# A change to a kernel

A Trainium2 kernel in raw Bass. Each change is traced through the code before it is run; then its result is given, and at the end why.

## The inputs

From the reference program:

~~~python
kernel_name = 'mk_cond_seq_d4_seqx_r4_4664d1'
~~~

The reference program's inputs, by name, type and shape:

~~~text
x: float32 [16, 256, 256]
condB_dt: float32 [16]
itok_B_0_15: int32 [16]
condB_t: float32 [16]
itok_B_34_63: int32 [16]
fside_Bx16xSxS_0: float32 [16, 16, 256, 256]
mask_Bx1xSxS_bk0: bool [16, 1, 256, 256]
L0_cond_A_grid: float32 [2, 256, 256]
L0_cond_B_grid: float32 [3, 256, 256]
L1_cond_down_W: float32 [64, 256]
L1_cond_down_b: float32 [64]
L1_cond_up_W: float32 [256, 64]
L1_cond_up_b: float32 [256]
L1_cond_expert_W: float32 [16, 64, 64]
L1_cond_expert_b: float32 [16, 64]
L1_cond_domain_emb: float32 [16, 64]
L1_cond_ln_gamma: float32 [256]
L1_cond_ln_beta: float32 [256]
L2_cond_W1: float32 [128, 512]
L2_cond_b1: float32 [512]
L2_cond_W2: float32 [512, 512]
L2_cond_b2: float32 [512]
L2_cond_Wsc: float32 [512, 256]
L2_cond_bsc: float32 [256]
L2_cond_Wsh: float32 [512, 256]
L2_cond_bsh: float32 [256]
L2_cond_gamma: float32 [256, 256]
L2_cond_beta: float32 [256, 256]
L2_cond_W_in: float32 [256, 256]
L2_cond_b_in: float32 [256]
L2_cond_W_out: float32 [256, 256]
L2_cond_b_out: float32 [256]
L3_cond_W_ada: float32 [256, 512]
L3_cond_b_ada: float32 [512]
L3_cond_Wq: float32 [256, 256]
L3_cond_bq: float32 [256]
L3_cond_Wk: float32 [256, 256]
L3_cond_bk: float32 [256]
L3_cond_Wv: float32 [256, 256]
L3_cond_bv: float32 [256]
L3_cond_Wo: float32 [256, 256]
L3_cond_bo: float32 [256]
L3_cond_W1: float32 [256, 1024]
L3_cond_b1: float32 [1024]
L3_cond_W2: float32 [1024, 256]
L3_cond_b2: float32 [256]
L3_cond_g2: float32 [256]
L3_cond_beta2: float32 [256]
~~~

## The kernel

This version passes the check below. Parts that the changes do not touch are left out, as marked.

~~~python
from contextlib import ExitStack
import numpy as np
import concourse.bass as bass
from concourse import mybir
ALU = mybir.AluOpType
ACT = mybir.ActivationFunctionType
# ... lines 7 to 12 stand in the diff
B, S, D = 16, 256, 256
PAIRS = B // 2
H, DH = 16, 16
A, E = 64, 16
EROW = 32
FF = 1024
FB = FF // P
C4 = 512
NC = 8
# ... lines 22 to 25 left out
BATCH = 4
TILE = 32
# ... lines 28 to 31 left out
LEAD = 1
HEADS = 2 * H
Q_PART = [2, 1, 0, 1, 0, 0]
# ... lines 35 to 37 left out
STACK = len(Q_PART) * DH
# ... lines 39 to 42 left out
(C_SCALE, C_SHIFT, C_ONESC, C_SHIFT3) = (0, 2, 4, 6)
LAG_T, LAG_V = 2, 3
SLOTS = HEADS
# ... lines 46 to 88 stand in the diff
GROUPS = HEADS // GROUP
BATCHES = HEADS // BATCH
ORDER = [0, 2, 4, 6, 1, 3, 5, 7]
PR = 2
SIG = 1.702
WARM = {"begin": 50, ("w_in", 0): 8}
def wait_alone(eng, sem, value):
    eng.wait_ge(sem, value)
    eng.nop(nofuse=True)
def window(ap, offset, dims):
    first = list(ap.ap[0])
    return bass.AP(ap.tensor, ap.offset + offset, [first] + [list(d) for d in dims])
def adapter_to_attention_kernel(nc, i, out):
    with ExitStack() as keep:
        def sb(name, shape, dt=F32):
            return keep.enter_context(nc.sbuf_tensor(name, shape, dt))
        def sem(name):
            return keep.enter_context(nc.semaphore(name))
# ... lines 107 to 118 left out
        upT = sb("upT", [P, 2, D])
        gammaT = sb("gammaT", [P, 2, S])
# ... lines 121 to 134 stand in the diff
        x4_flat = x4[:, :, :].rearrange("p c n -> p (c n)")
        rows_dram = nc.dram_tensor("rows_dram", [B, 2 * D], F32, kind="Internal").ap()
# ... lines 137 to 141 left out
        cb = sb("cb", [P, NC])
# ... lines 143 to 155 left out
        h1, h2 = (x4_flat[:, n:n + 4 * TILE].rearrange("p (m b) -> p m b", m=4) for n in (688, 816))
        edg = x4_flat[:, 560:624].rearrange("p (m c e) -> p m c e", m=4, c=2)
        F = sb("F", [P, 4, D])
        bufs = sb("front", [P, 2, 9, 2, D])
        p_a0, p_b0, p_b1, p_b2, p_u, p_w, X1, X3, x1 = ([bufs[:, b, n] for b in range(2)] for n in range(9))
        x1T = p_a0
        hidT = [t[:, 0, 0:P] for t in p_b0]
        expT = [t[:, 1, 0:P] for t in p_b0]
        res1 = p_b1
        xs = p_b2
        x2 = p_u
# ... lines 167 to 169 left out
        x2b = X3
        x3 = x1
        xn3 = p_b1
        qkf = [p_a0, p_b0]
        rest = [p_b2, p_u]
        part_room = [bufs[:, b, 5:8].rearrange("p n t s -> p (n t s)").bitcast(BF16) for b in range(2)]
# ... lines 176 to 186 stand in the diff
        mask_add = sb("mask_add", [P, 4, S], BF16)
        nmax = sb("nmax", [P, HEADS, 2])
        Pr = sb("Pr", [P, PR, 2, S])
        PT = sb("PT", [P, BATCH, 2, S])
        rsum = sb("rsum", [P, GROUPS, 2, GROUP])
# ... lines 192 to 198 stand in the diff
        cond_raw = tanh[:, P:3 * P]
# ... lines 200 to 213 stand in the diff
        gs = sb("gs", [P, 2, 2])
# ... lines 215 to 221 left out
        G, SP_, TP = (keep.enter_context(nc.psum_tensor(n, [P, 2, 512], F32))
                      for n in ("G", "scores_ps", "PT_ps"))
        CP, FP = (keep.enter_context(nc.psum_tensor(n, [P, 512], F32)) for n in ("ctx_ps", "ff_ps"))
# ... lines 225 to 230 stand in the diff
        a_loaded, l0_loaded, adapter_loaded, norm_loaded, film_loaded, qkv_loaded, back_loaded = (
            sem(n) for n in ("a_loaded", "l0_loaded", "adapter_loaded", "norm_loaded",
# ... lines 233 to 235 left out
        h1_mm, h1_ok, h2_mm, h2_ok, cond_mm, cond_ok, eb_mm, eb_ok, sel_mm, sel_ok, sel_stored = (
            sem(n) for n in ("h1_mm", "h1_ok", "h2_mm", "h2_ok", "cond_mm", "cond_ok", "eb_mm", "eb_ok", "sel_mm",
                             "sel_ok", "sel_stored"))
        scaled, ones_set = sem("scaled"), sem("ones_set")
        gA0_in, gB0_in, gB1_in, gA1_in, gB2_in = (sem(f"{n}_in") for n in ("gA0", "gB0", "gB1", "gA1", "gB2"))
        small_loaded, trig_loaded, c1_loaded, c2_loaded, c3_loaded, pad_set, ids_loaded = (
# ... lines 242 to 247 stand in the diff
        bias_loaded = [sem(f"bias_loaded{n}") for n in range(RING)]
        prods = sem("prods")
# ... lines 250 to 253 left out
        x2_ok, x2_tr, win_mm, x2b_ok, wout_mm, xn3_ok, x3_tr, x4T_ok, V_ok = (
            sem(n) for n in ("x2_ok", "x2_tr", "win_mm", "x2b_ok", "wout_mm", "xn3_ok", "x3_tr", "x4T_ok", "V_ok"))
        qkv_mm = [sem(f"{n}_mm") for n in "qkv"]
# ... lines 257 to 265 left out
        score_mm, biased, prob_ok, pt_tr, pt_ok, pv_mm, ctx_ok = (
            sem(n) for n in ("score_mm", "biased", "prob_ok", "pt_tr", "pt_ok", "pv_mm", "ctx_ok"))
        ctx_tr, spread_ok, ctxT_ok, wo_mm, x5_ok, hn_ok, hn_tr, hT_ok = (
            sem(n) for n in ("ctx_tr", "spread_ok", "ctxT_ok", "wo_mm", "x5_ok", "hn_ok", "hn_tr", "hT_ok"))
        x5b_ok, w1_mm, tanh_ok, ff_ok, w2_mm, out_ok = (
            sem(n) for n in ("x5b_ok", "w1_mm", "tanh_ok", "ff_ok", "w2_mm", "out_ok"))
        done = {n: sem(f"{n}_links") for n in ("front", "back")}
# ... lines 273 to 280 left out
        def mat(name):
            return i[name].rearrange("(c p) n -> p c n", p=P)
# ... lines 283 to 289 left out
        def bank(step, j, b, m=0):
            if not ends(j, b):
                return Ft
            return END_W1[m] if step == "w1" else {"ctx": GF[0], "wo": GF[1], "hn": SB[0]}[step]
# ... lines 294 to 330 left out
        def seqs(step, j, n):
            return [b for b in range(2) if slot(step, j, b) == n]
        def once(step, j, n):
            return j == 0 and AT_FIRST[step][0] == n
        def pieces(step, j, n):
            return [(b, m) for b in range(2) for m in range(len(slot(step, j, b))) if slot(step, j, b)[m] == n]
        def later(j):
            return j > 0
# ... lines 339 to 356 left out
        def _(sp):
# ... lines 358 to 362 left out
            def load_mask(j):
                sp.dma_start(mask_raw[:, :, :], mask_in[j]).then_inc(mask_loaded, 16)
            def load_stacks(j, b, g):
# ... lines 366 to 375 stand in the diff
                    for b in range(2):
                        if c == SP_AT["front"][b] and not last:
                            wait_alone(sp, x1_pre, LEAD + 2 * j + b + 1)
# ... lines 379 to 386 stand in the diff
                        load_rows(j, 1)
                    if c == SP_AT["rows"][0] and not last:
                        wait_alone(sp, x4_ok, 2 * (2 * j + 2))
# ... lines 390 to 405 left out
            for dst, name in ((gradT, "gradT"), (lapT, "lapT")):
                sp.dma_start(dst[:, :, :], mat(name)).then_inc(l0_loaded, 16)
# ... lines 408 to 414 stand in the diff
            for dst, name in ((ln_g, "L1_cond_ln_gamma"), (ln_b, "L1_cond_ln_beta")):
                sp.dma_start(dst[:, :], i[name].partition_broadcast(P)).then_inc(norm_loaded, 16)
# ... lines 417 to 427 left out
            sp.wait_ge(sel_stored, 4 * 16)
# ... lines 429 to 444 stand in the diff
            sp.wait_ge(rows_stored, 16)
# ... lines 446 to 451 left out
        def _(pool):
# ... lines 453 to 462 left out
            def front(j, n):
# ... lines 464 to 475 left out
                if once("s_fill", j, n):
                    nc.gpsimd.memset(V[:, :, :, :], 0.0).then_inc(ones_set, 1)
                    nc.gpsimd.tensor_copy(identb[:, :], ident[:, :]).then_inc(identb_ok, 1)
# ... lines 479 to 484 stand in the diff
                    pool.wait_ge(x1_ok, 2 * j + b + 1)
                    nc.gpsimd.tensor_tensor(res1[b], x1[b], bc(up_b[:, :], 2), ALU.add).then_inc(res1_ok, 1)
# ... lines 487 to 508 left out
            def back(j, n):
# ... lines 510 to 516 left out
                for b in seqs("inv5", j, n):
                    inv_std(back_var[:, 2 * b:2 * b + 2, 0], back_rstd[:, 2 * b:2 * b + 2, 0], back_var_ok,
# ... lines 519 to 525 stand in the diff
            def masks(j, n, with_back):
# ... lines 527 to 542 left out
        def _(dve):
# ... lines 544 to 578 left out
            def front(j, n):
# ... lines 580 to 645 left out
                if once("s_condt", j, n):
                    dve.wait_ge(cond_tr, 1)
                    for m in range(NC):
                        one = 1.0 if C_ONESC <= m < C_SHIFT3 else 0.0
# ... lines 650 to 660 stand in the diff
                    if later(j):
# ... lines 662 to 729 left out
                for b in seqs("x3", j, n):
# ... lines 731 to 734 left out
                    row_stats(link, x3[b], stats[:, mine, :], mv[:, mine, :], var[:, b, :], var_ok[b])
                for b in seqs("xn3", j, n):
# ... lines 737 to 742 stand in the diff
# ... lines 743 to 749 left out
                for b in seqs("V", j, n):
                    dve.wait_ge(qkv_mm[2], 2 * j + b + 1)
                    if later(j):
# ... lines 753 to 770 stand in the diff
                    dve.wait_ge(x4_ok, 2 * (2 * j + b + 1))
                    if later(j):
                        dve.wait_ge(stored[b], 16 * j)
                    nc.vector.tensor_tensor(x5[:, half, :], bank("wo", j, b), x4[:, half, :], ALU.add).then_inc(x5_ok, 1)
# ... lines 775 to 777 left out
                for b in seqs("hn", j, n):
# ... lines 779 to 784 stand in the diff
                    nc.vector.scalar_tensor_tensor(out=pair, in0=tanh_at(j, b, m), scalar=1.0, in1=pair,
                                                   op0=ALU.add, op1=ALU.mult).then_inc(ff_ok, 1)
# ... lines 787 to 832 left out
        def _(act):
            def evac(dst, src, done_sem, scale=1.0, b=0.0):
                ins = nc.scalar.activation(dst, src, ACT.Identity, bias=b, scale=scale)
                if done_sem is not None:
                    ins.then_inc(done_sem, 1)
            def front(j, n):
# ... lines 839 to 850 left out
                if once("s_h1", j, n):
                    act.wait_ge(h1_mm, 1)
# ... lines 853 to 867 stand in the diff
                for b in seqs("x1T", j, n):
# ... lines 869 to 880 left out
                for k in range(2):
                    for b in seqs(("y0", "y1")[k], j, n):
# ... lines 883 to 886 left out
                        for c in range(2):
                            ins = nc.scalar.activation(yT[b][:, c, :], src[:, c, :], ACT.Silu,
                                                       bias=cond[:, 2 * j + b, C_SHIFT + c:C_SHIFT + c + 1],
                                                       scale=cond[:, 2 * j + b, C_SCALE + c:C_SCALE + c + 1])
# ... lines 891 to 905 stand in the diff
                        act.dma_start(part_out[w, b], parts[w][b].rearrange("p j (c n) -> p j c n", c=2)
                                      ).then_inc(part_written[b], 16)
            def back(j, n):
# ... lines 909 to 916 stand in the diff
# ... lines 917 to 979 left out
        def _(pe):
# ... lines 981 to 988 left out
            def by_feature(w, xT, b):
                for m in range(2):
                    for c in range(2):
# ... lines 992 to 997 stand in the diff
                        ins = pe.matmul(GF[b][:, t, :], xT[:, c, t * P:(t + 1) * P], w[:, c, :],
                                        start=(c == 0), stop=(c == 1))
                return ins
            def front(j, n):
# ... lines 1002 to 1045 left out
                if once("s_condt", j, n):
                    pe.wait_ge(cond_raw_ok, 1)
# ... lines 1048 to 1053 stand in the diff
                    for m in range(4):
                        ins = pe.transpose(SP_[0:B, 1, m * P:(m + 1) * P], cond[:, :, C_ONESC + m], ident[:, :])
# ... lines 1056 to 1120 left out
                for b in seqs("x3_turn", j, n):
# ... lines 1122 to 1124 left out
                    turned(GF[b], xn3[b]).then_inc(x3_tr, 1)
# ... lines 1126 to 1141 stand in the diff
                        pe.wait_ge(out_ok, LEAD + 2 * j + b)
# ... lines 1143 to 1146 left out
                                               spread[:, (2 * c + t) * P:(2 * c + t + 1) * P], ident[:, :])
# ... lines 1148 to 1156 stand in the diff
                    ins.then_inc(wo_mm, 1)
                for b in seqs("hn_turn", j, n):
                    pe.wait_ge(hn_ok, 2 * j + b + 1)
# ... lines 1160 to 1173 stand in the diff
                        pe.wait_ge(ff_ok, (2 * j + b) * STEPS + piece + 1)
# ... lines 1175 to 1181 left out
                    t, part = divmod(piece, 2)
# ... lines 1183 to 1189 stand in the diff
                    if piece == 3:
                        ins.then_inc(w2_mm, 1)
            def scores(j, h, with_back):
# ... lines 1193 to 1202 left out
                pe.wait_ge(biased, LEAD + j * 2 * HEADS + 2 * max(h - 1, 0))
                pe.matmul(SP_[:, h % 2, :], identb[:, :], mask_add[:, 2 * b:2 * b + 2, :].rearrange("p q k -> p (q k)"),
# ... lines 1205 to 1212 stand in the diff
# ... lines 1213 to 1248 left out
_DIRECT = ['x', 'condB_dt', 'itok_B_0_15', 'condB_t', 'itok_B_34_63', 'fside_Bx16xSxS_0', 'mask_Bx1xSxS_bk0',
# ... lines 1250 to 1252 left out
           'L2_cond_W_in', 'L2_cond_b_in', 'L2_cond_W_out', 'L2_cond_b_out', 'L3_cond_W_ada', 'L3_cond_b_ada',
           'L3_cond_Wq', 'L3_cond_bq', 'L3_cond_Wk', 'L3_cond_bk', 'L3_cond_Wv', 'L3_cond_bv', 'L3_cond_Wo',
           'L3_cond_bo', 'L3_cond_W1', 'L3_cond_b1', 'L3_cond_W2', 'L3_cond_b2', 'L3_cond_g2', 'L3_cond_beta2']
_COLUMNS = ['L2_cond_b1', 'L2_cond_b2', 'L2_cond_bsc', 'L2_cond_bsh', 'L3_cond_b_ada', 'L2_cond_b_in', 'L3_cond_bq',
            'L3_cond_bk', 'L3_cond_g2', 'L3_cond_beta2', 'L3_cond_b1']
def _shape_constants():
    grad, lap = np.zeros((S, S), np.float32), np.zeros((S, S), np.float32)
    for r in range(1, S - 1):
        grad[r, r - 1], grad[r, r + 1] = -0.5, 0.5
# ... lines 1262 to 1303 left out
~~~

## The check

Each version is built for the chip and then run in the instruction-level simulator with its race detector on. The run must end, and the outputs must be finite and agree with the reference within bounds. A version can fail by a data race, a semaphore race, a deadlock, NaN or inf, wrong values, a read of memory that it has not written, or a refusal by the build. The simulator fills memory that was never written with NaN and refuses most reads of bytes that still belong to an earlier tile.

## Change 1, to the kernel above

~~~diff
--- before.py
+++ after.py
@@ -7,6 +7,7 @@
 AXX = mybir.AxisListType.X
 F32 = mybir.dt.float32
 BF16 = mybir.dt.bfloat16
+F32R = mybir.dt.float32r
 I32 = mybir.dt.int32
 U8 = mybir.dt.uint8
 P = 128
@@ -46,43 +47,48 @@
 TICKS = 4
 HEAD_AT = {"scores": 0, "turn_p": 0, "times_v": 0.25, "finish_ctx": 0, "bias_and_max": 0, "copy_pt": 0, "exps": 0,
            "masks": 0}
-AT = {"x4": (27.75, 46.25), "ctx_spread": (19.5, 40.5), "ctx": (19.75, 36.25), "ctx_scale": (19.5, 36.25),
-      "wo": (21.75, 37.25), "x5": (21.5, 38.75), "inv5": (21.75, 47.25), "hn": (22.5, 39.25), "hn_turn": (23.5, 41),
-      "hT": (23, 40.5), "x5b": (30.25, 47.5), "w1": ((25, 26.25, 28, 29.75), (41.75, 42.75, 43, 45.75)),
-      "h1": ((24.75, 26.25, 28.5, 28.75), (41.75, 42, 43.75, 44.75)),
-      "ff": ((26.5, 27, 29, 30.5), (42, 43.5, 44.5, 46)), "w2": ((31.5, 33.25, 34, 35), (46.5, 46.5, 48.5, 51)),
-      "out": (35, 51.25), "store": (36.75, 57.5), "prods_p": (0.5, 18.75), "prods": (0.75, 14), "diffs": (2, 16.5),
-      "edges": (2.75, 16.75), "l0": (4.75, 18.75), "x1": (4.75, 18.25), "relu": (5.25, 18.75),
-      "x1_turn": (6.25, 21.5), "x1T": (6.75, 20), "res1": (13, 20.75), "down": (8.5, 21.75), "hid": (8.25, 20.75),
-      "expert": (9.5, 22), "expT": (8.75, 21.25), "up": (9.75, 23), "xs": (9.75, 22.5), "inv0": (15.5, 29),
-      "x2": (10, 24.75), "stat0": (11.25, 25.75), "avg0": (11.25, 27.75), "var0": (11.5, 27.25),
-      "inv1": (18.25, 29.25), "x2_turn": (12.75, 28.5), "aff0": (12, 28.75), "x2b": (16, 44), "y0": (12, 28.5),
-      "w_in": (14, 30), "z": (14, 31.25), "avg1": (17.25, 32.5), "var1": (17.25, 32), "inv2": (19.25, 34.5),
-      "aff1": (18, 34), "y1": (18.5, 33.75), "w_out": (19, 35.75), "x3": (20, 36.5), "inv3": (20.5, 44.5),
-      "xn3": (22.25, 37), "x3_turn": (23.5, 38), "x4T": (22.5, 37.5), "q": (24.5, 39.5), "qf": (23.5, 39.25),
-      "q_split": (25.5, 40.25), "q_out": (25.25, 42), "k": (25.5, 41), "kf": (25, 40.5), "k_split": (26.75, 41.75),
-      "k_out": (28, 41.75), "v": (28.75, 46), "V": (29, 46.5), "mask": (20, 2)}
-AT_FIRST = {"s_sin": (0.25, 0.25), "s_se": (2.75, 2.75), "s_trig": (3.5, 3.5), "s_onehot": (4, 4),
-            "s_grid": (4.25, 4.25), "s_h1": (5.5, 5.5), "s_h2": (6.5, 6.5), "s_h2t": (6.75, 6.75), "s_sel": (2, 2),
-            "s_cond": (9.25, 9.25), "s_condt": (10.5, 10.5), "s_mask": (24.25, 24.25), "s_rows": (15.25, 15.25),
-            "x4": (28, 46.75), "s_fill": (4.25, 4.25), "s_bq": (7.75, 7.75), "s_w2": (34.25, 34.25),
-            "prods_p": (0.25, 7), "prods": (5.5, 6), "diffs": (5.5, 13), "edges": (5.5, 13.25), "l0": (3.25, 19.5),
-            "x1": (5.75, 18.25), "relu": (3, 11.5), "x1_turn": (3.75, 21), "x1T": (3.75, 13), "res1": (5.75, 21.75),
-            "down": (6.25, 21), "hid": (5.75, 17), "expert": (6.5, 22), "expT": (6.5, 19.5), "up": (8.5, 22),
-            "xs": (6.75, 20.75), "inv0": (10.25, 28.75), "x2": (7.25, 21.75), "stat0": (8, 22), "avg0": (9.25, 25),
-            "var0": (10.25, 24), "inv1": (10.75, 31.5), "x2_turn": (12, 25), "aff0": (11.75, 24.5),
-            "x2b": (13.5, 34.5), "y0": (6.75, 30.5), "w_in": (16, 28.75), "z": (13.25, 27.5), "avg1": (17, 29.5),
-            "var1": (14.75, 30), "inv2": (15.75, 35.75), "aff1": (15, 32), "y1": (6.75, 32), "w_out": (20.5, 34.5),
-            "x3": (18.5, 35), "inv3": (25, 43.5), "xn3": (20.5, 37.75), "x3_turn": (22.5, 38.25), "x4T": (22, 38),
-            "q": (22.5, 40), "qf": (28, 39.75), "q_split": (22.25, 40.25), "q_out": (28, 40.75), "k": (22.5, 40.75),
-            "kf": (28, 40.5), "k_split": (22.25, 41), "k_out": (29, 42.75), "v": (28.5, 43.25), "V": (25.75, 44)}
-AT_LAST = {"ctx_spread": (23.25, 35.25), "ctx": (20.5, 41.25), "ctx_scale": (20.5, 38.5), "wo": (22, 46),
-           "x5": (22, 48.5), "inv5": (33.75, 45), "hn": (23.75, 53), "hn_turn": (24.25, 50.5), "hT": (23.5, 40),
-           "x5b": (37.25, 73), "w1": ((25.75, 26, 27.5, 29.25), (51.75, 54.75, 59.5, 71.5)),
-           "h1": ((24.75, 25.5, 27.25, 29), (47.5, 47.75, 54.25, 54.75)),
-           "ff": ((24.25, 26.5, 29.5, 30.5), (54.5, 54.5, 58.25, 65)),
-           "w2": ((31.25, 37, 47, 48.25), (67, 73.25, 75.75, 77.5)), "out": (55.25, 70), "store": (57, 68.75)}
-SP_AT = {"front": (0, 7), "stacks": (1, 2, 9, 11), "mask": 6, "rows": (12, 3)}
+AT = {"x4": (23.25, 46.25), "ctx_spread": (19.5, 42.5), "ctx": (19.5, 36.5), "ctx_scale": (19.5, 36.5),
+      "wo": (21.75, 37.5), "x5": (21.25, 37.75), "inv5": (20.75, 47.25), "hn": (22.5, 39.25), "hn_turn": (23.5, 41),
+      "hT": (22.5, 40.5), "hT_low": (24.5, 40.75), "x5b": (30.25, 50.5),
+      "w1": ((25, 26.25, 28, 29.75), (41.75, 42.75, 43, 45.75)),
+      "h1": ((24.25, 26.25, 28.5, 28.75), (41.75, 42, 43.75, 44.75)),
+      "ff": ((26.5, 27, 29, 30.25), (42, 43.5, 45.5, 46)), "w2": ((31, 33, 34.75, 35.75), (46.5, 46.5, 48.75, 51)),
+      "out": (35.75, 51.25), "store": (35.75, 63.5), "prods_p": (0, 18.75), "prods": (0.75, 14), "diffs": (2, 16.5),
+      "edges": (2.75, 16.75), "l0": (4.75, 18.75), "x1": (5.25, 18.25), "relu": (5.5, 19.75),
+      "x1_turn": (6.5, 21.25), "x1T": (6.75, 20.25), "res1": (13, 19.5), "down": (8.5, 21.75), "hid": (8.25, 21),
+      "expert": (9.5, 22.25), "expT": (8.75, 21.75), "up": (9.75, 23), "xs": (9.5, 22.5), "inv0": (16, 29),
+      "x2": (10.75, 24.75), "stat0": (11.25, 25.75), "avg0": (12.75, 27.75), "var0": (11.5, 28.75),
+      "inv1": (18.25, 30.5), "x2_turn": (13, 28.5), "aff0": (12.25, 28.75), "x2b": (16.75, 42.5),
+      "y0": (12.25, 28.5), "w_in": (14, 30), "z": (14, 30.5), "avg1": (17, 32.5), "var1": (17.25, 32),
+      "inv2": (19.25, 34.75), "aff1": (18, 34), "y1": (18.5, 34.75), "w_out": (19, 36), "x3": (20.25, 36.5),
+      "inv3": (20.25, 43), "xn3": (22.25, 37.25), "x3_turn": (23.5, 37.5), "x4T": (22.5, 37.75),
+      "x4T_low": (23.25, 38.75), "q": (24.75, 39.75), "qf": (23, 39), "q_split": (25.25, 40.5), "q_out": (25.25, 42),
+      "k": (25.5, 41), "kf": (25, 40.5), "k_split": (26.75, 41), "k_out": (27, 41.75), "v": (27, 46),
+      "V": (29, 47.75), "mask": (23, 0)}
+AT_FIRST = {"s_sin": (0.5, 0.5), "s_se": (5, 5), "s_trig": (4.25, 4.25), "s_onehot": (3.25, 3.25),
+            "s_grid": (1.25, 1.25), "s_h1": (2, 2), "s_h2": (6.5, 6.5), "s_h2t": (6.75, 6.75), "s_sel": (2, 2),
+            "s_cond": (9.25, 9.25), "s_condt": (10.5, 10.5), "s_mask": (25, 25), "s_rows": (17.25, 17.25),
+            "x4": (28.25, 44.75), "s_fill": (10, 10), "s_seq": (12.5, 12.5), "s_row": (16, 16), "s_parts": (14, 14),
+            "s_w1_0": (34.75, 34.75), "s_w1_1": (39, 39), "s_w1_2": (40.75, 40.75), "s_w1_3": (45.25, 45.25),
+            "s_w2": (31.5, 31.5), "prods_p": (0.25, 1.25), "prods": (5.5, 6), "diffs": (5.5, 12.5),
+            "edges": (5.5, 13.25), "l0": (3.25, 19.5), "x1": (5.75, 18.25), "relu": (3, 11.5), "x1_turn": (3.5, 21),
+            "x1T": (3.75, 13), "res1": (6.75, 21.75), "down": (6.25, 21.5), "hid": (5.75, 17), "expert": (6.5, 22),
+            "expT": (6, 20), "up": (8.5, 22), "xs": (6.75, 21.75), "inv0": (10.25, 29.75), "x2": (7.25, 21.75),
+            "stat0": (8, 22.25), "avg0": (9.25, 25), "var0": (9.25, 24), "inv1": (10.75, 31.5),
+            "x2_turn": (11.25, 25), "aff0": (11.75, 24.5), "x2b": (13.25, 34.5), "y0": (7.25, 30.5),
+            "w_in": (15.25, 27.75), "z": (14.25, 27.5), "avg1": (17, 28), "var1": (14.75, 29.75),
+            "inv2": (17.25, 35.75), "aff1": (18, 32), "y1": (8.25, 32.25), "w_out": (20, 34), "x3": (18.5, 35),
+            "inv3": (25, 41.5), "xn3": (20.5, 37.75), "x3_turn": (22.5, 38.25), "x4T": (22, 38),
+            "x4T_low": (21.75, 38.25), "q": (22.5, 40), "qf": (22.5, 39.5), "q_split": (22.25, 40.25),
+            "q_out": (28, 40.75), "k": (22.5, 40.75), "kf": (28, 40.5), "k_split": (22.25, 41), "k_out": (29, 42),
+            "v": (25.5, 43), "V": (25.75, 43.5)}
+AT_LAST = {"ctx_spread": (22.75, 35.25), "ctx": (20.25, 42.5), "ctx_scale": (20.5, 38.5), "wo": (22, 45.25),
+           "x5": (22, 49), "inv5": (32.75, 47), "hn": (23.5, 53), "hn_turn": (24.5, 48.75), "hT": (23.75, 42.5),
+           "hT_low": (24.25, 53), "x5b": (36.5, 68), "w1": ((25.75, 26, 27.5, 29.25), (53.75, 54.75, 58.75, 71.5)),
+           "h1": ((24.75, 25.5, 27.25, 29), (47.5, 47.75, 52.75, 54.25)),
+           "ff": ((24.25, 26.5, 29.5, 31.25), (53.75, 53.75, 57.5, 64.25)),
+           "w2": ((31.25, 37, 47, 48.25), (67.75, 73.25, 76, 77.5)), "out": (56, 76.75), "store": (57.25, 71.5)}
+SP_AT = {"front": (1, 3), "stacks": (1, 5, 8, 10), "mask": 12, "rows": (14, 2)}
 END = 2 * SLOTS
 STEPS = FB // 2
 GROUP = 8
@@ -121,14 +127,16 @@
         betaT = sb("betaT", [P, 2, S])
         w_in = sb("w_in", [P, 2, D])
         w_out = sb("w_out", [P, 2, D])
-        wq, wk, wv, wo = (sb(n, [P, 2, D]) for n in ("wq", "wk", "wv", "wo"))
-        w1 = sb("w1", [P, 2, FF])
+        wo = sb("wo", [P, 2, D])
+        qkv_high, qkv_low = ([sb(f"{n}_{part}", [P, 2, D], F32R) for n in ("wq", "wk", "wv")] for part in ("high", "low"))
+        w1_high, w1_low = (sb(f"w1_{part}", [P, 2, FF], F32R) for part in ("high", "low"))
         w2 = sb("w2", [P, FB, D])
-        b_in, bq, bk, g2, beta2 = (sb(n, [P, 2]) for n in ("b_in", "bq", "bk", "g2", "beta2"))
+        b_in, bq, bk, bv, g2, beta2 = (sb(n, [P, 2]) for n in ("b_in", "bq", "bk", "bv", "g2", "beta2"))
+        qkv_b = sb("qkv_b", [P, 3, 2, B])
         b1 = sb("b1", [P, FB])
         b1s = sb("b1s", [P, FB])
-        up_b, ln_g, ln_b, b_out, bv, bo, b2 = (
-            sb(n, [P, D]) for n in ("up_b", "ln_g", "ln_b", "b_out", "bv", "bo", "b2"))
+        up_b, ln_g, ln_b, b_out, bo, b2 = (
+            sb(n, [P, D]) for n in ("up_b", "ln_g", "ln_b", "b_out", "bo", "b2"))
         cond = sb("cond", [P, B, NC])
         ada = sb("ada", [P, 2 * D])
         x4 = sb("x4", [P, 4, D])
@@ -176,11 +184,12 @@
         parts = [[part_room[b][:, w * 6 * D:(w + 1) * 6 * D].rearrange("p (j n) -> p j n", j=3) for b in range(2)]
                  for w in range(2)]
         ew = sb("ew", [P, B, A])
-        qs = sb("q_stack", [P, H * 2 * S], BF16)
-        ks = sb("k_stack", [P, H * 2 * S], BF16)
-        stacks = [t[0:STACK, :].rearrange("p (b h n) -> p b h n", b=2, h=H) for t in (qs, ks)]
+        qs = sb("q_stack", [P, H * S], BF16)
+        ks = sb("k_stack", [P, H * S], BF16)
+        stacks = [t[0:STACK, :].rearrange("p (g h n) -> p g h n", g=2, h=GROUP) for t in (qs, ks)]
         ffT = sb("ffT", [P, FB, S])
-        x4T = sb("x4T", [P, 2, 2 * S])
+        x4T_high, x4T_low = (sb(f"x4T_{part}", [P, 2, S], F32R) for part in ("high", "low"))
+        hT_high, hT_low = (sb(f"hT_{part}", [P, 2, S], F32R) for part in ("high", "low"))
         V = sb("V", [P, 4, H // 2, PAIR_W])
         bias = sb("bias", [P, RING, CH * 2, S])
         mask_raw = sb("mask_raw", [P, 4, S], U8)
@@ -192,7 +201,7 @@
         rinv = sb("rinv", [P, GROUPS, 2, GROUP])
         tanh = sb("tanh", [P, 2 * S])
         ctxU = sb("ctxU", [P, 2, 2 * S])
-        ctxT = sb("ctxT", [P, 2, 2 * S])
+        ctxT = sb("ctxT", [P, 2, S])
         spread = tanh
         rows = tanh[0:B, :]
         h2_raw = tanh[:, 0:P]
@@ -200,14 +209,16 @@
         x5 = sb("x5", [P, 4, D])
         x5b = x5
         end_ffT = qs[:, 0:H * S].bitcast(F32).rearrange("p (f n) -> p f n", f=FB)
-        etab = qs[0:EROW + 1, :].bitcast(F32)
+        etab = bias[0:EROW + 1, :, :, :].rearrange("p r q k -> p (r q k)")
         sel = ks[:, 0:4 * 512].bitcast(F32)
         cW1 = PT[:, 0, :, :].rearrange("p c s -> p (c s)")
         gA1, halfA = (PT[:, n, :, :] for n in (1, 2))
         cW2 = ffT[:, :, :].rearrange("p (c x) s -> p c (x s)", x=2)
         cWsc = x5
         cWsh = ctxU[:, :, :].rearrange("p c (x s) -> p (c x) s", x=2)
-        cWada = ctxT
+        cWada = ks[:, H * S // 2:H * S].bitcast(F32).rearrange("p (c n) -> p c n", c=2)
+        w_raw = [Pr[:, 0, :, :], Pr[:, 1, :, :], PT[:, 3, :, :]]
+        w1_raw = ffT[:, :, :].rearrange("p (c x) s -> p c (x s)", c=2)
         stats = sb("stats", [P, 4, 6])
         mv = sb("mv", [P, 4, 2])
         ms = sb("ms", [P, 2, 2])
@@ -225,6 +236,7 @@
         Gt = G[:, :, :].rearrange("p c (t n) -> p (c t) n", t=2)
         GF = [G[:, b, :].rearrange("p (c s) -> p c s", c=2) for b in range(2)]
         Ft = FP[:, :].rearrange("p (t n) -> p t n", t=2)
+        seq_b = TP[:, 0, 0:6 * B].rearrange("p (w m b) -> p w m b", w=3, m=2)
         SB, TB = ([x[:, b, :].rearrange("p (t n) -> p t n", t=2) for b in range(2)] for x in (SP_, TP))
         END_W1 = [TB[0], TB[1], SB[1], GF[0]]
         END_W2 = [GF[1][:, 0, :], SB[0][:, 1, :]]
@@ -242,6 +254,9 @@
             sem(n) for n in ("small_loaded", "trig_loaded", "c1_loaded", "c2_loaded", "c3_loaded", "pad_set", "ids_loaded"))
         h2_raw_ok, h2_tr, cond_raw_ok, cond_tr = (sem(n) for n in ("h2_raw_ok", "h2_tr", "cond_raw_ok", "cond_tr"))
         rows_tr, rows_ok, rows_stored, x4_ok = (sem(n) for n in ("rows_tr", "rows_ok", "rows_stored", "x4_ok"))
+        w1_loaded, seq_mm, seq_ok, row_mm, qkv_parts, w1_parts = (
+            sem(n) for n in ("w1_loaded", "seq_mm", "seq_ok", "row_mm", "qkv_parts", "w1_parts"))
+        x4T_low_ok, hT_low_ok = sem("x4T_low_ok"), sem("hT_low_ok")
         ada_loaded = [sem(f"ada_loaded{b}") for b in range(2)]
         f_loaded, ew_loaded = ([sem(f"{n}{b}") for b in range(2)] for n in ("f_loaded", "ew_loaded"))
         mask_loaded = sem("mask_loaded")
@@ -366,10 +381,12 @@
                 mine = slice(g * GROUP, (g + 1) * GROUP)
                 if g == 0:
                     wait_alone(sp, part_written[b], (j + 1) * 32)
+                if b or later(j):
+                    wait_alone(sp, score_mm, (2 * j + b - 1) * H + (g + 1) * GROUP)
                 for w, order in enumerate((Q_PLACE, K_PART)):
                     for s, count in STACK_RUNS:
                         src = part_in[w, b, order[s] * DH:(order[s] + count) * DH, mine]
-                        sp.dma_start(stacks[w][s * DH:(s + count) * DH, b, mine, :], src
+                        sp.dma_start(stacks[w][s * DH:(s + count) * DH, g, :, :], src
                                      ).then_inc(stack_loaded[2 * b + g], 16)
             def turn(j, first, last):
                 for c in range(NCH):
@@ -379,8 +396,6 @@
                             load_front(j + 1, b)
                         for g in range(2):
                             if c == SP_AT["stacks"][2 * b + g]:
-                                if not first:
-                                    wait_alone(sp, score_mm, (j - 1) * HEADS + b * H + (g + 1) * GROUP)
                                 load_stacks(j, b, g)
                     if c == SP_AT["rows"][1]:
                         wait_alone(sp, x4_ok, 2 * (2 * j + 1))
@@ -408,7 +423,7 @@
             for dst, src in ((cW2, mat("L2_cond_W2")), (cb2[:, :], i["L2_cond_b2"])):
                 sp.dma_start(dst, src).then_inc(c2_loaded, 16)
             for dst, src in ((cWsc[:, :, :], mat("L2_cond_Wsc")), (cWsh, mat("L2_cond_Wsh")),
-                             (cWada[:, :, :], mat("L3_cond_W_ada")), (cb[:, 0:2], i["L2_cond_bsc"]),
+                             (cWada, mat("L3_cond_W_ada")), (cb[:, 0:2], i["L2_cond_bsc"]),
                              (cb[:, 2:4], i["L2_cond_bsh"]), (cb[:, 4:8], i["L3_cond_b_ada"])):
                 sp.dma_start(dst, src).then_inc(c3_loaded, 16)
             load_front(0, 1)
@@ -429,16 +444,21 @@
             for part, seq in enumerate((slice(0, 2), slice(2, B))):
                 for t in range(2):
                     sp.dma_start(ew[t * A:(t + 1) * A, seq, :], sel_in[:, seq, :]).then_inc(ew_loaded[part], 16)
-            for dst, name in ((wq, "L3_cond_Wq"), (wk, "L3_cond_Wk"), (wv, "L3_cond_Wv")):
-                sp.dma_start(dst[:, :, :], mat(name)).then_inc(qkv_loaded, 16)
+            for dst, name in zip(w_raw, ("L3_cond_Wq", "L3_cond_Wk", "L3_cond_Wv")):
+                sp.dma_start(dst, mat(name)).then_inc(qkv_loaded, 16)
             for dst, name in ((bq, "L3_cond_bq"), (bk, "L3_cond_bk")):
                 sp.dma_start(dst[:, :], i[name]).then_inc(qkv_loaded, 16)
-            for dst, name in ((bv, "L3_cond_bv"), (bo, "L3_cond_bo")):
-                sp.dma_start(dst[:, :], i[name].partition_broadcast(P)).then_inc(qkv_loaded, 16)
-            for dst, name in ((wo, "L3_cond_Wo"), (w1, "L3_cond_W1"), (w2, "L3_cond_W2")):
-                sp.dma_start(dst[:, :, :], mat(name)).then_inc(back_loaded, 16)
-            for dst, name in ((g2, "L3_cond_g2"), (beta2, "L3_cond_beta2"), (b1, "L3_cond_b1")):
-                sp.dma_start(dst[:, :], i[name]).then_inc(back_loaded, 16)
+            for c in range(2):
+                sp.dma_start(bv[:, c:c + 1], i["L3_cond_bv"].rearrange("(c p o) -> c p o", c=2, o=1)[c]
+                             ).then_inc(qkv_loaded, 16)
+            sp.dma_start(bo[:, :], i["L3_cond_bo"].partition_broadcast(P)).then_inc(qkv_loaded, 16)
+            sp.dma_start(wo[:, :, :], mat("L3_cond_Wo")).then_inc(w1_loaded, 16)
+            sp.dma_start(beta2[:, :], i["L3_cond_beta2"]).then_inc(w1_loaded, 16)
+            sp.dma_start(b1[:, :], i["L3_cond_b1"]).then_inc(w1_loaded, 16)
+            sp.wait_ge(h2_mm, 1)
+            sp.dma_start(w1_raw, mat("L3_cond_W1")).then_inc(w1_loaded, 16)
+            sp.dma_start(w2[:, :, :], mat("L3_cond_W2")).then_inc(back_loaded, 16)
+            sp.dma_start(g2[:, :], i["L3_cond_g2"]).then_inc(back_loaded, 16)
             sp.dma_start(b2[:, :], i["L3_cond_b2"].partition_broadcast(P)).then_inc(back_loaded, 16)
             sp.wait_ge(rows_ok, 2)
             sp.dma_start(rows_dram, rows[:, :]).then_inc(rows_stored, 16)
@@ -479,6 +499,21 @@
                 if once("s_mask", j, n):
                     next_mask(0, 0)
                     next_mask(0, 1)
+                if once("s_parts", j, n):
+                    pool.wait_ge(qkv_loaded, 8 * 16)
+                    for w in range(3):
+                        nc.gpsimd.tensor_copy(qkv_high[w][:, :, :], w_raw[w]).then_inc(qkv_parts, 1)
+                        pool.wait_ge(qkv_parts, 2 * w + 1)
+                        nc.gpsimd.tensor_tensor(qkv_low[w][:, :, :], w_raw[w], qkv_high[w][:, :, :], ALU.subtract
+                                                ).then_inc(qkv_parts, 1)
+                for k in range(4):
+                    if once(f"s_w1_{k}", j, n):
+                        c, mine = k // 2, slice(k % 2 * 512, (k % 2 + 1) * 512)
+                        pool.wait_ge(w1_loaded, 4 * 16)
+                        nc.gpsimd.tensor_copy(w1_high[:, c, mine], w1_raw[:, c, mine]).then_inc(w1_parts, 1)
+                        pool.wait_ge(w1_parts, 2 * k + 1)
+                        nc.gpsimd.tensor_tensor(w1_low[:, c, mine], w1_raw[:, c, mine], w1_high[:, c, mine], ALU.subtract
+                                                ).then_inc(w1_parts, 1)
                 for b in seqs("res1", j, n):
                     if not later(j):
                         pool.wait_ge(adapter_loaded, 6 * 16)
@@ -519,7 +554,7 @@
                             back_rstd_ok, 2 * j + b + 1)
                 for b in seqs("x5b", j, n):
                     if not later(j):
-                        pool.wait_ge(back_loaded, 7 * 16)
+                        pool.wait_ge(back_loaded, 3 * 16)
                     pool.wait_ge(hn_ok, 2 * j + b + 1)
                     half = slice(2 * b, 2 * b + 2)
                     nc.gpsimd.tensor_tensor(x5b[:, half, :], x5[:, half, :], bc(b2[:, :], 2), ALU.add).then_inc(x5b_ok, 1)
@@ -650,11 +685,23 @@
                         at = 2 * P + m % 2 * P + m // 2 * TILE
                         nc.vector.tensor_scalar(cond[:, :, m], SP_[:, 0, at:at + B], cb[:, m:m + 1], one,
                                                 ALU.add, ALU.add).then_inc(cond_ok, 1)
+                if once("s_seq", j, n):
+                    dve.wait_ge(seq_mm, 2)
+                    for c in range(2):
+                        nc.vector.tensor_scalar(qkv_b[:, 2, c, :], seq_b[:, 2, c, :], bv[:, c:c + 1], None,
+                                                ALU.add).then_inc(seq_ok, 1)
+                    for c in range(2):
+                        nc.vector.tensor_scalar(qkv_b[:, 0, c, :], seq_b[:, 0, c, :], bq[:, c:c + 1], DH ** -0.5,
+                                                ALU.add, ALU.mult).then_inc(seq_ok, 1)
+                        nc.vector.tensor_scalar(qkv_b[:, 1, c, :], seq_b[:, 1, c, :], bk[:, c:c + 1], None,
+                                                ALU.add).then_inc(seq_ok, 1)
+                    nc.vector.tensor_tensor(b1[:, :], b1[:, :], TP[:, 0, 6 * B:6 * B + FB], ALU.add).then_inc(seq_ok, 1)
                 if once("s_rows", j, n):
                     dve.wait_ge(rows_tr, 1)
-                    dve.wait_ge(qkv_loaded, 7 * 16)
                     nc.vector.tensor_copy(rows[:, 0:D], SP_[0:B, 1, 0:D]).then_inc(rows_ok, 1)
-                    nc.vector.tensor_tensor(rows[:, D:2 * D], SP_[0:B, 1, D:2 * D], bo[0:B, :], ALU.add).then_inc(rows_ok, 1)
+                    link(nc.vector.tensor_tensor(rows[:, D:2 * D], SP_[0:B, 1, D:2 * D], bo[0:B, :], ALU.add))
+                    dve.wait_ge(row_mm, 1)
+                    nc.vector.tensor_tensor(rows[:, D:2 * D], rows[:, D:2 * D], TP[0:B, 1, 0:D], ALU.add).then_inc(rows_ok, 1)
                 for b in seqs("prods", j, n):
                     mine = slice(2 * b, 2 * b + 2)
                     dve.wait_ge(f_loaded[b], (j + 1) * 16)
@@ -737,6 +784,13 @@
                     mine = slice(2 * b, 2 * b + 2)
                     dve.wait_ge(rstd_ok[b], 4 * j + 4)
                     row_norm(xn3[b], x3[b], mv[:, mine, :], rstd[:, b, :]).then_inc(xn3_ok, 1)
+                for b in seqs("x4T_low", j, n):
+                    dve.wait_ge(x4T_ok, LEAD + 2 * j + b + 1)
+                    for c in range(2):
+                        ins = nc.vector.scalar_tensor_tensor(
+                            out=x4T_low[:, c, :], in0=GF[b][:, c, :], scalar=cond[:, 2 * j + b, C_ONESC + c:C_ONESC + c + 1],
+                            in1=x4T_high[:, c, :], op0=ALU.mult, op1=ALU.subtract)
+                    ins.then_inc(x4T_low_ok, 1)
                 for w in range(2):
                     for b in seqs(("q_split", "k_split")[w], j, n):
                         dve.wait_ge(qk_ok[w], 2 * j + b + 1)
@@ -753,18 +807,17 @@
                         dve.wait_ge(pv_mm, LEAD + (j - 1) * BATCHES + (b + 1) * BATCHES // 2)
                     else:
                         dve.wait_ge(ones_set, 1)
-                        dve.wait_ge(qkv_loaded, 7 * 16)
                     for t in range(2):
-                        ins = nc.vector.tensor_tensor(
+                        ins = nc.vector.tensor_copy(
                             window(V[:, :, :, :], (2 * b + t) * (H // 2) * PAIR_W, [[PAIR_W, H // 2], [2 * DH, 2], [1, DH]]),
-                            GF[b][:, t, :].rearrange("p (i e d) -> p i e d", e=2, d=DH),
-                            bv[:, :].rearrange("p (i e d) -> p i e d", e=2, d=DH), ALU.add)
+                            GF[b][:, t, :].rearrange("p (i e d) -> p i e d", e=2, d=DH))
                     ins.then_inc(V_ok, 1)
             def back(j, n):
                 for b in seqs("ctx_scale", j, n):
                     mine = slice(b * S, (b + 1) * S)
                     dve.wait_ge(ctx_tr, 2 * j + b + 1)
-                    nc.vector.tensor_tensor(ctxT[:, :, mine], bank("ctx", j, b), ctxU[:, :, mine], ALU.mult).then_inc(ctxT_ok, 1)
+                    dve.wait_ge(wo_mm, LEAD + 2 * j + b)
+                    nc.vector.tensor_tensor(ctxT[:, :, :], bank("ctx", j, b), ctxU[:, :, mine], ALU.mult).then_inc(ctxT_ok, 1)
                 for b in seqs("x5", j, n):
                     half = slice(2 * b, 2 * b + 2)
                     dve.wait_ge(wo_mm, LEAD + 2 * j + b + 1)
@@ -779,6 +832,13 @@
                     half = slice(2 * b, 2 * b + 2)
                     dve.wait_ge(back_rstd_ok, 2 * j + b + 1)
                     row_norm(ff_at(j, b)[:, 0:2, :], x5[:, half, :], back_mv[:, half, :], back_rstd[:, half, 0]).then_inc(hn_ok, 1)
+                for b in seqs("hT_low", j, n):
+                    dve.wait_ge(hT_ok, 2 * j + b + 1)
+                    for c in range(2):
+                        ins = nc.vector.scalar_tensor_tensor(
+                            out=hT_low[:, c, :], in0=bank("hn", j, b)[:, c, :], scalar=g2[:, c:c + 1],
+                            in1=hT_high[:, c, :], op0=ALU.mult, op1=ALU.subtract)
+                    ins.then_inc(hT_low_ok, 1)
                 for b, m in pieces("ff", j, n):
                     dve.wait_ge(tanh_ok, (2 * j + b) * STEPS + m + 1)
                     pair = ff_at(j, b)[:, 2 * m:2 * m + 2, :].rearrange("p f n -> p (f n)")
@@ -853,15 +913,12 @@
                     for m in range(4):
                         nc.scalar.activation(h1[:, m, 0:B], CP[:, m * B:(m + 1) * B], ACT.Silu,
                                              bias=cb1[:, m:m + 1]).then_inc(h1_ok, 1)
-                if once("s_bq", j, n):
-                    act.wait_ge(qkv_loaded, 7 * 16)
-                    nc.scalar.mul(bq[:, :], bq[:, :], DH ** -0.5).then_inc(scaled, 1)
-                    act.wait_ge(scaled, 1)
                 if once("s_w2", j, n):
-                    act.wait_ge(back_loaded, 7 * 16)
+                    act.wait_ge(back_loaded, 3 * 16)
+                    act.wait_ge(seq_ok, 7)
                     nc.scalar.mul(b1s[:, :], b1[:, :], SIG / 2).then_inc(scaled, 1)
                     nc.scalar.mul(w2[:, :, :], w2[:, :, :], 0.5).then_inc(scaled, 1)
-                    act.wait_ge(scaled, 3)
+                    act.wait_ge(scaled, 2)
                 for b in seqs("relu", j, n):
                     act.wait_ge(x1_pre, LEAD + 2 * j + b + 1)
                     nc.scalar.activation(x1[b], x1[b], ACT.Relu).then_inc(x1_ok, 1)
@@ -891,15 +948,19 @@
                         ins.then_inc(y_ok[b], 1)
                 for b in seqs("x4T", j, n):
                     act.wait_ge(x3_tr, 2 * j + b + 1)
+                    if b or later(j):
+                        act.wait_ge(qkv_mm[2], 2 * j + b)
                     for c in range(2):
-                        evac(x4T[:, c, b * S:(b + 1) * S], GF[b][:, c, :], x4T_ok if c else None,
-                             scale=cond[:, 2 * j + b, C_ONESC + c:C_ONESC + c + 1], b=cond[:, 2 * j + b, C_SHIFT3 + c:C_SHIFT3 + c + 1])
+                        evac(x4T_high[:, c, :], GF[b][:, c, :], x4T_ok if c else None,
+                             scale=cond[:, 2 * j + b, C_ONESC + c:C_ONESC + c + 1])
                 for w in range(2):
                     for b in seqs(("qf", "kf")[w], j, n):
+                        if not later(j):
+                            act.wait_ge(seq_ok, 6)
                         act.wait_ge(qkv_mm[w], 2 * j + b + 1)
                         for c in range(2):
                             evac(qkf[w][b][:, c, :], GF[b][:, c, :], qk_ok[w] if c else None,
-                                 scale=(DH ** -0.5, 1.0)[w], b=(bq, bk)[w][:, c:c + 1])
+                                 scale=(DH ** -0.5, 1.0)[w], b=qkv_b[:, w, c, 2 * j + b:2 * j + b + 1])
                 for w in range(2):
                     for b in seqs(("q_out", "k_out")[w], j, n):
                         act.wait_ge(split_ok[w], 2 * j + b + 1)
@@ -909,8 +970,7 @@
                 for b in seqs("hT", j, n):
                     act.wait_ge(hn_tr, 2 * j + b + 1)
                     for c in range(2):
-                        evac(ctxT[:, c, b * S:(b + 1) * S], bank("hn", j, b)[:, c, :], hT_ok if c else None, scale=g2[:, c:c + 1],
-                             b=beta2[:, c:c + 1])
+                        evac(hT_high[:, c, :], bank("hn", j, b)[:, c, :], hT_ok if c else None, scale=g2[:, c:c + 1])
                 for b, m in pieces("h1", j, n):
                     act.wait_ge(w1_mm, (2 * j + b) * STEPS + m + 1)
                     if m > 0 and not ends(j, b):
@@ -992,6 +1052,23 @@
                         ins = pe.matmul(GF[b][:, m, :], w[:, c, m * P:(m + 1) * P], xT[:, c, :],
                                         start=(c == 0), stop=(c == 1))
                 return ins
+            def in_parts(dst, stat, moving):
+                for c in range(2):
+                    for s, x in ((0, 0), (0, 1), (1, 0)):
+                        ins = pe.matmul(dst, stat[s][:, c, :], moving[x][:, c, :],
+                                        start=(c == 0 and s == x), stop=(c == 1 and s == 1))
+                return ins
+            x4T_parts, hT_parts = (x4T_high, x4T_low), (hT_high, hT_low)
+            def by_feature_parts(w, b):
+                for m in range(2):
+                    mine = slice(m * P, (m + 1) * P)
+                    ins = in_parts(GF[b][:, m, :], [t[w][:, :, mine] for t in (qkv_high, qkv_low)], x4T_parts)
+                return ins
+            def by_token_parts(w, b):
+                for t in range(2):
+                    mine = slice(t * P, (t + 1) * P)
+                    ins = in_parts(GF[b][:, t, :], [x[:, :, mine] for x in x4T_parts], [part[w] for part in (qkv_high, qkv_low)])
+                return ins
             def by_token(w, xT, b):
                 for t in range(2):
                     for c in range(2):
@@ -1048,6 +1125,27 @@
                     for c in range(2):
                         ins = pe.transpose(SP_[:, 0, (2 + c) * P:(3 + c) * P], cond_raw[:, c * P:(c + 1) * P], ident[:, :])
                     ins.then_inc(cond_tr, 1)
+                if once("s_seq", j, n):
+                    pe.wait_ge(cond_ok, NC)
+                    pe.wait_ge(qkv_loaded, 8 * 16)
+                    pe.wait_ge(sel_ok, 2)
+                    for w in (2, 0, 1):
+                        for m in range(2):
+                            for c in range(2):
+                                ins = pe.matmul(seq_b[:, w, m, :], w_raw[w][:, c, m * P:(m + 1) * P], cond[:, :, C_SHIFT3 + c],
+                                                start=(c == 0), stop=(c == 1))
+                    ins.then_inc(seq_mm, 1)
+                    pe.wait_ge(w1_loaded, 4 * 16)
+                    for f in range(FB):
+                        for c in range(2):
+                            ins = pe.matmul(TP[:, 0, 6 * B + f:6 * B + f + 1], w1_raw[:, c, f * P:(f + 1) * P],
+                                            beta2[:, c:c + 1], start=(c == 0), stop=(c == 1))
+                    ins.then_inc(seq_mm, 1)
+                if once("s_row", j, n):
+                    pe.wait_ge(seq_ok, 2)
+                    for c in range(2):
+                        ins = pe.matmul(TP[0:B, 1, 0:D], qkv_b[:, 2, c, :], wo[:, c, :], start=(c == 0), stop=(c == 1))
+                    ins.then_inc(row_mm, 1)
                 if once("s_rows", j, n):
                     pe.wait_ge(cond_ok, NC)
                     pe.wait_ge(eb_ok, 1)
@@ -1126,16 +1224,16 @@
                 for b in seqs("q", j, n):
                     if not later(j):
                         warm(("q", b))
-                    pe.wait_ge(x4T_ok, LEAD + 2 * j + b + 1)
+                    pe.wait_ge(x4T_low_ok, 2 * j + b + 1)
                     if not later(j):
-                        pe.wait_ge(qkv_loaded, 7 * 16)
-                    by_feature(wq, x4T[:, :, b * S:(b + 1) * S], b).then_inc(qkv_mm[0], 1)
+                        pe.wait_ge(qkv_parts, 6)
+                    by_feature_parts(0, b).then_inc(qkv_mm[0], 1)
                 for b in seqs("k", j, n):
                     pe.wait_ge(qk_ok[0], 2 * j + b + 1)
-                    by_feature(wk, x4T[:, :, b * S:(b + 1) * S], b).then_inc(qkv_mm[1], 1)
+                    by_feature_parts(1, b).then_inc(qkv_mm[1], 1)
                 for b in seqs("v", j, n):
                     pe.wait_ge(qk_ok[1], 2 * j + b + 1)
-                    by_token(wv, x4T[:, :, b * S:(b + 1) * S], b).then_inc(qkv_mm[2], 1)
+                    by_token_parts(2, b).then_inc(qkv_mm[2], 1)
             def back(j, n):
                 for b in seqs("ctx", j, n):
                     if not ends(j, b):
@@ -1148,9 +1246,7 @@
                     ins.then_inc(ctx_tr, 1)
                 for b in seqs("wo", j, n):
                     pe.wait_ge(ctxT_ok, 2 * j + b + 1)
-                    if not later(j):
-                        pe.wait_ge(back_loaded, 7 * 16)
-                    for t in range(2 * b, 2 * b + 2):
+                    for t in range(2):
                         for c in range(2):
                             ins = pe.matmul(bank("wo", j, b)[:, t % 2, :], ctxT[:, c, t * P:(t + 1) * P], wo[:, c, :],
                                             start=(c == 0), stop=(c == 1))
@@ -1160,14 +1256,15 @@
                     turned(bank("hn", j, b), ff_at(j, b)[:, 0:2, :]).then_inc(hn_tr, 1)
                 for b, m in pieces("w1", j, n):
                     if m == 0:
-                        pe.wait_ge(hT_ok, 2 * j + b + 1)
+                        pe.wait_ge(hT_low_ok, 2 * j + b + 1)
+                        if not later(j):
+                            pe.wait_ge(w1_parts, 8)
                     elif not ends(j, b):
                         pe.wait_ge(tanh_ok, (2 * j + b) * STEPS + m)
                     for e in range(2):
                         f = 2 * m + e
-                        for c in range(2):
-                            ins = pe.matmul(bank("w1", j, b, m)[:, e, :], w1[:, c, f * P:(f + 1) * P], ctxT[:, c, b * S:(b + 1) * S],
-                                            start=(c == 0), stop=(c == 1))
+                        ins = in_parts(bank("w1", j, b, m)[:, e, :],
+                                       [t[:, :, f * P:(f + 1) * P] for t in (w1_high, w1_low)], hT_parts)
                     ins.then_inc(w1_mm, 1)
                 for b, piece in pieces("w2", j, n):
                     if ends(j, b):
@@ -1183,7 +1280,7 @@
                     if piece == 0:
                         pe.wait_ge(ff_ok, (2 * j + b + 1) * STEPS)
                         if not later(j):
-                            pe.wait_ge(scaled, 3)
+                            pe.wait_ge(scaled, 2)
                     for f in range(part * FB // 2, (part + 1) * FB // 2):
                         ins = pe.matmul(Ft[:, t, :], ffT[:, f, t * P:(t + 1) * P], w2[:, f, :],
                                         start=(f == 0), stop=(f == FB - 1))
@@ -1205,8 +1302,8 @@
                           start=True, stop=False)
                 for q in range(2):
                     ins = pe.matmul(SP_[:, h % 2, q * S:(q + 1) * S],
-                                    stacks[0][:, b, hh, q * P:(q + 1) * P],
-                                    stacks[1][:, b, hh, :], start=False, stop=(q == 1))
+                                    stacks[0][:, hh // GROUP, hh % GROUP, q * P:(q + 1) * P],
+                                    stacks[1][:, hh // GROUP, hh % GROUP, :], start=False, stop=(q == 1))
                 ins.then_inc(score_mm, 1)
             def turn_p(j, n, with_back):
                 which = lagged(j, n, LAG_T, with_back)
~~~

### Trace

1. Hunks in order.
- `F32R` added.
- `AT`, `AT_FIRST`, `AT_LAST`, `SP_AT` retimed; new steps `x4T_low`, `hT_low`, `s_seq`, `s_row`, `s_parts`, `s_w1_0..3`; `s_bq` gone.
- Weights become `qkv_high/low`, `w1_high/low` in F32R; `bv` becomes [P,2]; `qkv_b` new.
- `qs`, `ks` halved, indexed by group `g`; `x4T_high/low`, `hT_high/low`, `ctxT` hold one sequence.
- Aliases: `etab` on `bias`, `cWada` on upper `ks`, `w_raw` on `Pr[:,0]`, `Pr[:,1]`, `PT[:,3]`, `w1_raw` on `ffT`.
- `seq_b` in `TP[:,0]`; eight semaphores added.
- Sync: `score_mm` wait moved into `load_stacks`; loads regrouped on `qkv_loaded`, `w1_loaded`, `back_loaded`.
- Pool: high/low splits; `back_loaded` 3*16.
- Vector: `s_seq`, `s_rows`, `x4T_low`, `V` without bias, `ctx_scale` waits `wo_mm`, `hT_low`.
- Scalar: `s_bq` removed, `scaled` 2, `x4T`, `qf/kf`, `hT` rewritten.
- Tensor: `in_parts`, `s_seq`, `s_row`, q/k/v, wo, w1, scores indices.

2. Space per partition. Removed: wq,wk,wv 6 KiB, w1 8, bv 1, stacks 16, ctxT 2, x4T 4 = 37 KiB. Added: qkv parts 12, w1 parts 16, x4T parts 4, hT parts 4, qkv_b 384 B = about 36.4 KiB. The total shrinks slightly.

3. Load counts. `qkv_loaded`: 3 weights + bq, bk + 2 bv + bo = 8 DMAs, waits use `8 * 16`. `w1_loaded`: wo, beta2, b1, w1_raw = 4, waits `4 * 16`. `back_loaded`: w2, g2, b2 = 3. `seq_ok`: 2 + 4 + 1 = 7. `qkv_parts` 6, `w1_parts` 8, `scaled` 2. Every final wait equals the full total. `seq_ok >= 2` and `>= 6` count increments from the single Vector queue, bv first, matching `s_row` and `qf`.

4. Removed waits. `wo` lost `back_loaded`; Tensor already passed `pe.wait_ge(w1_loaded, 4 * 16)` in `s_seq` (10.5 < 12.5 < 16), covering `s_row` and `wo`. Vector's `bo`, `bq`, `bk`, `bv`, `b1` reads follow `seq_mm >= 2`, which follows both load waits. `g2` on Scalar follows `s_w2` (j=0); Vector's `hT_low` follows `hT_ok`.

5. Stack reloads. Wait value `(2j+b-1)*16 + (g+1)*8`. j=0,b=1: 8 and 16, scores of sequence 0 groups 0 and 1. j=1,b=0: 24, 32. j=7,b=1: 232, 240, below the total 256. Each is the previous sequence's last reader of slot g. Does the sync queue block bias chunks that those scores need? With `"stacks": (1, 5, 8, 10)` the answer depends on `NCH`, `CH`, `RING`, which are left out. The first load (j=0,b=0) overwrites `sel` and `cWada`; it waits `part_written`, downstream of `cond_ok` and `sel_stored` use, so those readers are finished.

6. Alias sizes. `cWada`: 2048 bf16 = 1024 fp32 = [2,512], matching W_ada; `sel` takes elements 0..2047, disjoint. `end_ffT` needs H*S bf16 = 2048 fp32 = 8×256, the whole new `qs`; its guard is left out. `w1_raw` overlays `cW2`; `sp.wait_ge(h2_mm, 1)` precedes that load. `ffT` is next written by `hn` in `back`, downstream of attention; Pool's `s_w1_3` at 45.25 of j=0 reads it. Pool's later `inv5` feeds `back_rstd_ok`, which `hn` waits on, so an order exists through Pool, provided pool completions chain; `s_w1_3` precedes it in Pool's stream. `Pr`, `PT[:,3]` are rewritten only after scores, which follow q's `qkv_parts >= 6`. `etab` on `bias`: the first bias load's waits are left out apart from `rows_stored`, which follows `eb_ok` through `rows_tr`.

7. PSUM `TP[:,0]`. Groups at columns 0..95 and 96..103 run one after another, each with its own `start`; finished data stays when bits clear. Vector reads only after `seq_mm >= 2`. `s_row` writes `TP[:,1]`, another bank, while Vector may still read bank 0. `pe.wait_ge(sel_ok, 2)` guards earlier users, which are left out.

8. `in_parts` flags. Order (0,0),(0,1),(1,0) for c=0,1: start only at c=0,(0,0); stop only at c=1,(1,0). One group of six per destination, closed before the next m starts.

9. `x4T_high/low` reuse. Scalar waits `qkv_mm[2] >= 2j+b`, the previous sequence's v. j=0: v(b=0) at 25.5, x4T(b=1) at 38. j=1: v(0,1) at 43 = slot 11 of turn 0, x4T(1,0) at 22.5. v(1,0) 27, x4T(1,1) 37.75. No cycle. Vector's low write follows `x4T_ok`, so it inherits the wait. Bank GF[b]: Scalar reads, then Vector after `x4T_ok`, then Tensor after `x4T_low_ok`; serial.

10. `ctxT`. `wo_mm >= LEAD + 2j + b` means 2j+b wo groups done: 1 at (0,0) met by the lead, 16 at (7,1). wo(b=0) 21.75 precedes ctx_scale(b=1) 36.5. `x4` writer's reads are left out.

11. `hT_high/low` reuse has no explicit wait. Is w1 of the previous sequence finished? `hT` waits `hn_tr`, raised by a Tensor transpose; the Trainium skill, TensorE page, states matmuls complete in program order. Middle turns: w1(b=0) ends 29.75, hn_turn(b=1) 41; w1(b=1) ends 45.75, next hn_turn(b=0) 55.5. Last: 29.25 < 48.75. Closed. Bank Ft: `hn` transposes, Scalar, Vector, then w1 after `hT_low_ok`.

12. Arithmetic. q = Wq·(scale·xn) + (shift·Wq + bq), scaled by DH^-0.5 in both terms. V's bias `shift·Wv + bv` moves through Wo into the `rows` term, valid as softmax rows sum to 1. b1 gains beta2·W1 before `b1s`, guarded by `seq_ok >= 7`. In-place `rows` add is separated by `link`. If F32R writes round, high+low keeps the precision.

13. Legality. F32R tensors are written by Pool, Scalar and Vector, never by a sync DMA, so the cast rule of the Trainium skill's DMA page is respected; matmuls pair F32R with F32R. Vector ops take one PSUM input. Pool touches SBUF only. `bv` loads move one element per partition, a last dim of 1. On F32R as an engine input (`in1=x4T_high`) and on one-column fp32 matmuls the Trainium skill does not say.

14. Weighing. Every printed count agrees and every new shared buffer has a closing line. The riskiest new access is Scalar's overwrite of `hT_high`, closed by `act.wait_ge(hn_tr, 2 * j + b + 1)` with Tensor program order; next is the load of `w1_raw` over `cW2` in the `ffT` alias, closed by `sp.wait_ge(h2_mm, 1)`. Remaining risk lies in build handling of F32R and in unseen schedule lines. A pass is forecast.

Verdict before the run: it passes the check (chance of passing: 66 in 100).

### Result

The version passed the check. It also gave the right result on a Trainium2 chip.

## Why change 1 passed

A near version failed with a data race:

~~~text
PsumBankConflict: PSUM bank conflict (core 0): DVE READ(PT_ps) and the earlier PE WRITE(PT_ps) both use PSUM bank 4, partitions 0-31, and nothing orders them: the earlier instruction is PE instruction #144 and engine DVE is only synchronized with PE instructions through #134.
Prior Instruction I-8535 :  PE Matmult out=[dt.float32@PT_ps_set+100:[[1024, 128], [1, 1]]] in=[dt.float32@beta2_set+1:[[2, 128], [1, 1]], dt.float32@ffT_set+1536:[[2048, 128], [1, 128]]] start_tensor_calc=False stop_tensor_calc=True tile_size=(128, 128) tile_position=(0, 0) 
[cut]
~~~

From that version to this one (the hunks that bear on the fault; 5 others are left out):

~~~diff
--- before.py
+++ after.py
@@ -679,5 +687,5 @@
                                                 ALU.add, ALU.add).then_inc(cond_ok, 1)
                 if once("s_seq", j, n):
-                    dve.wait_ge(seq_mm, 1)
+                    dve.wait_ge(seq_mm, 2)
                     for c in range(2):
                         nc.vector.tensor_scalar(qkv_b[:, 2, c, :], seq_b[:, 2, c, :], bv[:, c:c + 1], None,
@@ -688,5 +696,4 @@
                         nc.vector.tensor_scalar(qkv_b[:, 1, c, :], seq_b[:, 1, c, :], bk[:, c:c + 1], None,
                                                 ALU.add).then_inc(seq_ok, 1)
-                    dve.wait_ge(seq_mm, 2)
                     nc.vector.tensor_tensor(b1[:, :], b1[:, :], TP[:, 0, 6 * B:6 * B + FB], ALU.add).then_inc(seq_ok, 1)
                 if once("s_rows", j, n):
~~~

The easiest place to break is the new `s_seq` step. Tensor fills one PSUM bank, `TP[:, 0]`, in two stages: `seq_b` in columns 0 to 95, raising `seq_mm` to 1, then the `w1_raw` by `beta2` products in columns 96 to 103, raising it to 2. The passing version opens Vector's step with `dve.wait_ge(seq_mm, 2)`, so every read follows all 28 matmuls.

The near version had `dve.wait_ge(seq_mm, 1)` there and waited for 2 only before the `b1` add. The message fits: I-8535 reads `beta2` and `ffT` (the room of `w1_raw`) and writes `PT_ps` at +100, which is 6·16 + 4, so f = 4, c = 1. After #134, two matmuls per column put that one at #144. The Vector reader is cut from the message; since Vector is ordered only through #134, the read lies between the two waits, where the printed code has only the `tensor_scalar` reads of `seq_b`, in other columns of the bank.

The rule comes from the Trainium skill, page "PSUM — Partial Sum Buffer": two engines on one bank and quadrant at once collide even on disjoint columns, so PSUM is guarded by bank, not by address. It reports an error status and corrupted reads on trn2; no chip run of the near version is shown.

The trace in hindsight. The forecast was right. Step 7 decided it: "Vector reads only after `seq_mm >= 2`", with `s_row` in another bank; the near version placed that wait only after its `seq_b` reads. Step 14 overstates: it says every new shared buffer has a closing line, while step 6 found the guard of `end_ffT` and most waits for `etab` on `bias` left out. Steps 5, 6, 7 and 10 rested on left-out lines, and step 6's `ffT` order also on the proviso that Pool completions chain. The result settles step 13's doubts, since F32R engine operands and one-column matmuls built and gave right values on the chip, and step 5's doubt about the sync queue blocking, since the run ended.

To carry over. When a change packs several matmul results into one PSUM bank and signals them in stages, check that the reader's first wait counts the last write into that bank that does not itself wait for the reader, not only the write of the columns it reads.
